# A change to a kernel

A Trainium2 kernel in raw Bass. Each change is traced through the code before it is run; then its result is given, and at the end why.

## The inputs

From the reference program:

~~~python
kernel_name = 'mk_gnn_resnorm_d4_gnn_r8_03eb74'
~~~

The reference program's inputs, by name, type and shape:

~~~text
x: float32 [1250, 1024]
src: int32 [21250]
dst: int32 [21250]
edge_type_8: int32 [21250]
L0_gnn_W: float32 [1024, 1024]
L0_gnn_b: float32 [1024]
L1_gnn_W_self0: float32 [1024, 1024]
L1_gnn_W_neigh0: float32 [1024, 1024]
L1_gnn_b0: float32 [1024]
L1_gnn_W_self1: float32 [1024, 1024]
L1_gnn_W_neigh1: float32 [1024, 1024]
L1_gnn_b1: float32 [1024]
L2_gnn_rms_w: float32 [1024]
L2_gnn_W_down: float32 [1024, 256]
L2_gnn_Wl: float32 [256, 256]
L2_gnn_Wr: float32 [256, 256]
L2_gnn_att: float32 [4, 64]
L2_gnn_W_up: float32 [256, 1024]
L3_gnn_weight: float32 [8, 1024, 1024]
L3_gnn_root: float32 [1024, 1024]
L3_gnn_bias: float32 [1024]
L3_gnn_w_gate: float32 [2048, 1024]
L3_gnn_b_gate: float32 [1024]
~~~

## The kernel

This version passes the check below. Parts that the changes do not touch are left out, as marked.

~~~python
from contextlib import ExitStack
import concourse.bass as bass
from concourse import mybir
F32 = mybir.dt.float32
F32R = mybir.dt.float32r
F16 = mybir.dt.float16
I32 = mybir.dt.int32
ALU = mybir.AluOpType
ACT = mybir.ActivationFunctionType
AX = mybir.AxisListType
N = 1250
D = 1024
NT = 10
EP = 128
ET = 167
E_LAST = 41
NREL = 8
ROWS = [128] * 9 + [98]
# ... lines 19 to 21 left out
TPAD = 1280
RPAD = 10240
LN_EPS = 1e-5
RMS_EPS = 1e-6
# ... lines 26 to 29 left out
NX, NL, NZ, NB, NPT, NA, LAG = 4, 4, 7, 3, 11, 3, 5
# ... lines 31 to 56 left out
        self.h, self.step, self.n, self.at, self.total = h, step, 0, {}, 0
    def tick(self, *key):
        self.n += self.step
        self.at[key] = self.n
        return self.h, self.step
    def __call__(self, *key):
        return self.h, self.at[key] if Signal.counted else self.at.get(key, 0)
    def now(self):
        return self.h, self.n
class Banks:
# ... lines 67 to 79 left out
    def at(self, *key):
        return self.tiles[self.of.get(key, 0)]
    def taken_out(self, signal, *key):
        h, step = signal.tick("bank", *key)
        self.out[key] = signal.now()
        return h, step
# ... lines 86 to 88 left out
    def wait_ge(self, h, v):
        if v > self.seen.get(h, 0):
            self.seen[h] = v
            self.e.wait_ge(h, v)
class Rehearsal:
    def op(self, *a, **k):
        return self
    wait_ge = then_inc = dma_start = indirect_dma_start = matmul = transpose = activation = mul = memset = op
# ... lines 97 to 102 left out
def program(nc, x, xt, src, dst, ety, w0, b0, ws0, wn0, bb0, ws1, wn1, bb1, rmsw, wdown, wl, wr, att, wup, wupt,
            wrel, wslab, root, bias, wgate, bgate, out):
    ctx = ExitStack()
    with ctx:
        def at(name, shape, dt, kb):
            return nc.alloc_sbuf_tensor_at(name, shape, dt, offset=BASE + int(kb * KB))
        def dram(name, shape, dt=F32):
            return nc.dram_tensor(name, shape, dt, kind="Internal").ap()
        T0 = [dram(f"T0_{i}", (TPAD, N)) for i in range(3)]
        TR = dram("TR", (RPAD, N))
        EM = dram("EM", (TPAD, N * 4))
        X1 = dram("X1", (N, D))
# ... lines 115 to 121 stand in the diff
        XL = dram("XL", (N, 256))
        XR = dram("XR", (N, 256))
        UD = dram("UD", (NBR, N, D))
        VD = dram("VD", (NBR, 2, 128, D))
        XD = dram("XD", (2, 128, NT, D), F16)
        UP = dram("UP", (128, 2, 8, 256))
# ... lines 128 to 132 left out
        def landed(name):
            s = Signal(ctx.enter_context(nc.semaphore(name)), 16)
            signals.append(s)
            return s
        P, V, A, G = steps("tensor_done"), steps("vector_done"), steps("scalar_done"), steps("gpsimd_done")
# ... lines 138 to 141 left out
        slab_in, bd_out = [landed(f"slab_in{i}") for i in range(5)], landed("bd_out")
        x_in, x1_out = [landed(f"x_in{i}") for i in range(NX)], [landed(f"x1_out{i}") for i in range(NX)]
        w_in, t_out = [landed(f"w_in{i}") for i in range(2)], [landed(f"t_out{i}") for i in range(5)]
        t_in, h_in = [landed(f"t_in{i}") for i in range(5)], [landed(f"h_in{i}") for i in range(NL)]
        z_in, x2_out = [landed(f"z_in{i}") for i in range(NZ)], [landed(f"x2_out{i}") for i in range(NZ)]
        rf_in, vf_out = [landed(f"rf_in{i}") for i in range(6)], [landed(f"vf_out{i}") for i in range(3)]
        up_in, up_out = landed("up_in"), landed("up_out")
        wd_in, xl_out, ed_out = landed("wd_in"), landed("xl_out"), landed("ed_out")
        w2_in, wut_in = [landed(f"w2_in{i}") for i in range(3)], landed("wut_in")
        xw_out, ww_out = [landed(f"xw_out{i}") for i in range(3)], [landed(f"ww_out{i}") for i in range(2)]
        slab_w, u_out = [landed(f"slab_w{i}") for i in range(6)], [landed(f"u_out{i}") for i in range(NU)]
# ... lines 153 to 159 stand in the diff
        tr_in, w3_in = [landed(f"tr_in{i}") for i in range(NA)], [landed(f"w3_in{i}") for i in range(3)]
        xs_in, out_put = [landed(f"xs_in{i}") for i in range(3)], [landed(f"out_put{i}") for i in range(8)]
        psum = Banks([ctx.enter_context(nc.psum_tensor(f"ps{i}", [128, 512], F32)) for i in range(8)], P.h)
# ... lines 163 to 165 left out
        zero_w = at("zero_w", [128, N], F32, 200.46875)
        bc = at("bc", [128, D], F32, 3)
# ... lines 168 to 173 stand in the diff
        tt = [at(f"tt{i}", [128, 256], F32, 11.75 + i) for i in range(5)]
        trash_i = at("trash_i", [128, 2], I32, 17.5)
# ... lines 176 to 182 left out
        dis = at("dis", [128, 10], F32, 18.03125)
        dinv = at("dinv", [128, 10], F32, 18.09375)
        rms = at("rms", [128, 10], F32, 18.15625)
        t10 = at("t10", [128, 10], F32, 18.21875)
        mvb = at("mvb", [128, NT, 2], F32, 18.28125)
        rsd = at("rsd", [128, NT], F32, 18.375)
        vpe = at("vpe", [128, NT], F32, 18.4375)
# ... lines 190 to 192 left out
        O = 19.5
# ... lines 194 to 231 left out
        ed = at("ed", [128, NT, 4], F32, O + 187.5)
# ... lines 233 to 247 left out
        sc = at("sc", [128, NREL], F32, 17.40625)
        smx = at("smx", [128, NREL + 1], F32, 17.4375)
# ... lines 250 to 256 stand in the diff
        gT = at("gT", [128, 2, N], F32, O + 80)
# ... lines 258 to 264 stand in the diff
        ml16 = at("ml16", [128, 8, 640], F16, mid + 20)
        whl16 = [at(f"whl16{i}", [128, 2, 8, 128], F16, O + (105, 113, 172.25)[i]) for i in range(3)]
# ... lines 267 to 298 left out
        heads = [(i, h) for i in range(NT) for h in range(4)]
# ... lines 300 to 304 left out
        def four(ps, r):
            return ps[:, :].rearrange("p (m c) -> p m c", m=4)[:, :, 0:r]
        def tensor(pe):
# ... lines 308 to 317 left out
            def equal_keys(n, ts):
                ps = psum.take("eq", n, ts[0], n=5)
                w.wait_ge(*V("key"))
                w.wait_ge(*G("const"))
# ... lines 322 to 357 left out
            sum_of(ps[:, 0:256], [(onesf[:, 0:1].broadcast_to([128, 128]), upt[:, k, :]) for k in range(8)]).then_inc(*P.tick("wmean"))
# ... lines 359 to 487 left out
            for g in range(BH):
                tall = TALL[g]
                for m0 in (0, tall // 2):
                    for m in range(m0, m0 + tall // 2):
                        psum.take("u", g, m)
                    for k in range(8):
                        t = sl[(8 * g + k) % NS]
                        w.wait_ge(*V("slab", 8 * g + k))
                        for m in range(m0, m0 + tall // 2):
# ... lines 497 to 510 left out
                            elif m == tall - 1:
                                i.then_inc(*P.tick("slab", 8 * g + k))
                P.at["slab", 8 * g + 7] = P.at["u", g, tall - 1]
# ... lines 514 to 523 stand in the diff
                    turn(ps, [(ps[0:ROWS[k], 128 * m:128 * m + r], pb[s][0:r, 128 * k:128 * k + ROWS[k]], ident[0:r, 0:r])
                              for m, k in enumerate(groups_of(k0))]).then_inc(*P.tick("pt", i, h, k0))
                def weighted_sum(g):
                    i, h = heads[g]
                    r = ROWS[i]
                    if h == 0:
                        psum.take("att", i, b=6 + i % 2)
                        w.wait_ge(*psum.empty("att", i))
                    w.wait_ge(*A("pt", i, h))
                    w.wait_ge(*V("pt", i, h))
                    sum_of(psum.at("att", i)[0:r, 65 * h:65 * h + 65],
                           [(pt[(3 * g + k // 4) % NPT][0:ROWS[k], k % 4, 0:r], xlx[0:ROWS[k], k, h, :])
                            for k in range(NT)]).then_inc(*P.tick("att", i, h))
# ... lines 537 to 697 left out
        def rsqrt(dve, w, y, v, t, *key):
            w.wait_ge(*A("sqrt", *key))
            dve.reciprocal(y, y).then_inc(*V.tick())
            w.wait_ge(*V.now())
            dve.tensor_tensor(t, v, y, ALU.mult).then_inc(*V.tick())
            w.wait_ge(*V.now())
            dve.tensor_tensor(t, t, y, ALU.mult).then_inc(*V.tick())
            w.wait_ge(*V.now())
            dve.tensor_scalar(out=t, in0=t, scalar1=-0.5, scalar2=1.5, op0=ALU.mult, op1=ALU.add).then_inc(*V.tick())
            w.wait_ge(*V.now())
            dve.tensor_tensor(y, y, t, ALU.mult).then_inc(*V.tick("rsqrt", *key))
# ... lines 709 to 719 left out
        def vector(dve):
# ... lines 721 to 762 left out
                dve.tensor_tensor(adr[:, n, s], ef[:, n, s], key[:, n, s], ALU.add).then_inc(*V.tick("adr", n, ts[-1]))
# ... lines 764 to 879 left out
            for d in TURN_D:
                r = ROWS[d]
                for g, (k0, n) in ((0, (0, 4)), (1, (4, 4)), (2, (8, 1)), (2, (9, 1))):
                    o = am[0:ROWS[k0], k0:k0 + n, 128 * d:128 * d + r]
                    if g == 1:
                        w.wait_ge(*P("am", d, g))
                        dve.tensor_copy(o, four(psum.at("am", d, g), r)).then_inc(*psum.taken_out(V, "am", d, g))
                    if k0 <= d < k0 + n:
                        if g == 1:
                            w.wait_ge(*V.now())
                        else:
                            w.wait_ge(*A("am", d, k0))
# ... lines 892 to 894 left out
            w_turn = [0]
            def low_weights(layer, n, q):
                for m in range(2):
# ... lines 898 to 901 left out
                    dve.tensor_tensor(wb[n][:, 1, :, c], wp[a][:, :, :], wb[n][:, 0, :, c].bitcast(F32),
                                      ALU.subtract).then_inc(*V.tick("wp", w_turn[0] - 1))
# ... lines 904 to 912 left out
            def finish_inner(q, i):
# ... lines 914 to 921 left out
                dve.scalar_tensor_tensor(out=tt[a][0:r, :], in0=ps[0:r, 256:512], scalar=dinv[0:r, i:i + 1], in1=tt[a][0:r, :],
                                         op0=ALU.mult, op1=ALU.add).then_inc(*psum.taken_out(V, "so", 0, q, i))
# ... lines 924 to 929 left out
            def finish_outer(q, i):
# ... lines 931 to 940 left out
                dve.scalar_tensor_tensor(out=o, in0=ps[0:r, 256:512], scalar=dinv[0:r, i:i + 1], in1=o, op0=ALU.mult,
                                         op1=ALU.add).then_inc(*psum.taken_out(V, "so", 1, q, i))
# ... lines 943 to 952 left out
            w.wait_ge(*bd_out("bd"))
            for layer in range(2):
# ... lines 955 to 959 left out
                for q in range(4):
# ... lines 961 to 974 left out
                    for i in range(NT):
# ... lines 976 to 979 left out
                        if i == 3 and q < 3:
# ... lines 981 to 988 stand in the diff
                    dve.tensor_tensor(wd[:, :, :], wd[:, :, :], rw[:, :, None].broadcast_to([128, 8, 256]),
                                      ALU.mult).then_inc(*V.tick("wd"))
# ... lines 991 to 1003 stand in the diff
                w.wait_ge(*s("last"))
# ... lines 1005 to 1011 left out
            for i in range(NT):
                r, ps = ROWS[i], psum.at("xlr", i)
                w.wait_ge(*P("xlr", i))
                dve.tensor_scalar(out=xlx[0:r, i, :, 0:64], in0=ps[0:r, 0:256].rearrange("p (h d) -> p h d", h=4),
                                  scalar1=rms[0:r, i:i + 1], scalar2=None, op0=ALU.mult).then_inc(*V.tick())
# ... lines 1017 to 1023 left out
            for i0, i1 in ((0, 5), (5, 9), (9, 10)):
                r, m = ROWS[i0], i1 - i0
                zz_ = zg[0:r, i0:i1, :] if i1 < 10 else zg9[0:r, :, :]
                zf = zz_.rearrange("p m f -> p (m f)")
                w.wait_ge(*V.now())
                for i in range(i0, i1):
                    dve.tensor_tensor(zz_[:, i - i0, :].rearrange("p (h d) -> p h d", h=4), xlx[0:r, i, :, 0:64],
                                      xrn[0:r, i, :].rearrange("p (h d) -> p h d", h=4), ALU.add).then_inc(*V.tick())
                w.wait_ge(*V.now())
                dve.scalar_tensor_tensor(out=zf, in0=zf, scalar=0.2, in1=zf, op0=ALU.mult, op1=ALU.max).then_inc(*V.tick())
# ... lines 1034 to 1044 stand in the diff
                w.wait_ge(*s("last"))
            def beside(n):
                pv, a = psum.at("wat", n)[:, 0:256].rearrange("p (g c) -> p g c", g=2), n % 2
                w.wait_ge(*A("wb_t", n))
                dve.tensor_tensor(wb_t[a][:, 1, :, :], pv, wb_t[a][:, 0, :, :].bitcast(F32), ALU.subtract).then_inc(
                    *psum.taken_out(V, "wat", n))
# ... lines 1051 to 1061 left out
            for b, t0 in enumerate(range(0, ET, NB)):
# ... lines 1063 to 1065 left out
                zl_, zr_, to = gl[a][:, 0:m, :], gr[a][:, 0:m, :], ee[:, t0:t0 + m, :].rearrange("p m h -> p (m h)")
# ... lines 1067 to 1071 left out
                                         op1=ALU.max).then_inc(*V.tick())
                w.wait_ge(*V.now())
# ... lines 1074 to 1080 stand in the diff
                    if SPLIT2[n] == b and n >= 3:
                        low2(n)
# ... lines 1083 to 1087 left out
            dve.tensor_reduce(out=smx[:, 0:NBR], in_=wmx[:, :].rearrange("p (r q) -> p r q", r=NBR), axis=AX.X,
                              op=ALU.max).then_inc(*V.tick())
# ... lines 1090 to 1107 stand in the diff
                w.wait_ge(*P("att", i, 3))
                dve.tensor_scalar(out=rd[0:r, a, :], in0=pv[:, :, 64], scalar1=1e-16, scalar2=None, op0=ALU.add).then_inc(*V.tick())
# ... lines 1110 to 1112 left out
                t = psum.taken_out(V, "att", i)
                V.at["gn", i] = V.n
                dve.tensor_tensor(gn[0:r, i, :].rearrange("p (h d) -> p h d", h=4), pv[:, :, 0:64],
                                  rd[0:r, a, :, None].broadcast_to([r, 4, 64]), ALU.mult).then_inc(*t)
            w.wait_ge(*P("wat", 15))
# ... lines 1118 to 1126 stand in the diff
                if 3 * g + 2 >= NPT:
                    w.wait_ge(*P("att", *heads[(3 * g + 2 - NPT) // 3]))
                dve.tensor_copy(pt[n][0:128, 0:1, 0:r], four(ps, r)[0:128, 0:1]).then_inc(*V.tick())
# ... lines 1130 to 1139 stand in the diff
            V.at["s9",] = V.n
            w.wait_ge(*P("s9"))
            w.wait_ge(*A("s9"))
            w.wait_ge(*A("gT", 9))
            for s in em_in:
# ... lines 1145 to 1174 left out
            dve.tensor_reduce(out=smx[0:NREL, NREL:], in_=psum.at("smx")[0:NREL, 0:128], axis=AX.X, op=ALU.max).then_inc(
# ... lines 1176 to 1181 left out
            for h in range(2):
                for o in range(8):
                    n = 8 * h + o
                    if h == 1 and o == 0:
                        w.wait_ge(*P("sc"))
                        dve.tensor_copy(sc[:, :], psum.at("sc")[:, 0:NREL]).then_inc(*psum.taken_out(V, "sc"))
# ... lines 1188 to 1393 left out
        def scalar(act):
            w = Waits(act)
            def root_of(y, v, vector_step, *key):
                w.wait_ge(*vector_step)
                act.activation(y, v, ACT.Sqrt).then_inc(*A.tick("sqrt", *key))
# ... lines 1399 to 1451 left out
            for i in range(NT):
# ... lines 1453 to 1455 left out
                act.activation(zt[a][0:r, :], zt[a][0:r, :], ACT.Identity, scale=rsd[0:r, i:i + 1],
                               bias=nmr[0:r, i:i + 1]).then_inc(*A.tick("x1", i))
# ... lines 1458 to 1464 left out
            for d in TURN_D:
                r = ROWS[d]
                w.wait_ge(*P("am", d, 0))
                act.activation(am[:, 0:4, 128 * d:128 * d + r], four(psum.at("am", d, 0), r), ACT.Copy).then_inc(
# ... lines 1469 to 1474 left out
                act.activation(am[0:98, 9:10, 128 * d:128 * d + r], four(psum.at("am", d, 2), r)[0:98, 1:2],
                               ACT.Copy).then_inc(*t)
            A.at["am",] = A.n
            w_turn = [0]
            def high_weights(layer, n, q):
                for m in range(2):
                    a = w_turn[0] % 2
                    w.wait_ge(*w_in[a](w_turn[0]))
                    if m == 0:
                        if layer == 0 and q == 0:
                            w.wait_ge(*P("am", 5 if n == 0 else 7, 2))
                            w.wait_ge(*bd_out("bd"))
# ... lines 1487 to 1508 left out
            def normalise_x2(i):
                r, a = ROWS[i], i % NZ
                w.wait_ge(*V("rs2", i))
                act.activation(zl[a][0:r, :], zl[a][0:r, :], ACT.Identity, scale=rsd[0:r, i:i + 1],
                               bias=nmr[0:r, i:i + 1]).then_inc(*A.tick("x2", i))
# ... lines 1514 to 1561 left out
            for i in range(NT):
                turned_rows("x2T", i, True)
# ... lines 1564 to 1572 stand in the diff
                    act.activation(xd[:, o, c0:c0 + cn], psum.at("xd", c, o)[:, 0:cn], ACT.Copy).then_inc(
                        *psum.taken_out(A, "xd", c, o))
# ... lines 1575 to 1581 stand in the diff
                    w.wait_ge(*P("wat", n - 3))
                elif n == 2:
# ... lines 1584 to 1596 left out
            for i in range(NT):
                r, a0 = ROWS[i], 128 * i * (N + 1)
                w.wait_ge(*V("ed", i))
                act.dma_start(diag[a0:a0 + (r - 1) * (N + 1) + 1:N + 1, :], ed[0:r, i, :]).then_inc(*ed_out.tick("last"))
            for s in t_out:
                w.wait_ge(*s("last"))
            def high_slab(q):
                if q < 2:
                    w.wait_ge(*V("ed", 9))
                elif q < 4:
                    w.wait_ge(*xl_out("last"))
                    w.wait_ge(*V("ed", 9))
# ... lines 1609 to 1617 left out
            def put_u(g, m):
# ... lines 1619 to 1625 left out
                act.activation(ue[a][0:rm, :], psum.at("u", g, m)[0:rm, :], ACT.Copy).then_inc(*t)
# ... lines 1627 to 1631 left out
            for n in range(16):
# ... lines 1633 to 1637 left out
                act.activation(wa_t[:, :], psum.at("wa", n)[:, 0:256], ACT.Copy).then_inc(*psum.taken_out(A, "wa", n))
                A.at["wa_t", n] = A.n
                for c, (c0, cn) in enumerate(CH):
# ... lines 1641 to 1644 left out
                    act.activation(xw_t[c][:, 0:cn], psum.at("xw", n, c)[:, 0:cn], ACT.Copy).then_inc(*t)
# ... lines 1646 to 1675 left out
                s.at["last",] = s.n
            act.activation(t10[:, 0:1], onesf[:, 0:1], ACT.Exp).then_inc(*A.tick())
# ... lines 1678 to 1701 stand in the diff
                    w.wait_ge(*P("gT", i - 1))
                    t = psum.taken_out(A, "gT", i - 1)
                    act.activation(gT[:, :, 128 * i - 128:128 * i], psum.at("gT", i - 1)[:, 0:256].rearrange(
                        "p (k c) -> p k c", k=2), ACT.Copy).then_inc(*t)
            w.wait_ge(*P("gT", 9))
            t = psum.taken_out(A, "gT", 9)
            A.at["gT", 9] = A.n
            act.activation(gT[:, :, 1152:1250], psum.at("gT", 9)[:, 0:256].rearrange("p (k c) -> p k c", k=2)[:, :, 0:98],
                           ACT.Copy).then_inc(*t)
# ... lines 1711 to 1724 left out
            def normalise_x3(tiles):
                for q in tiles:
                    r = ROWS[q]
                    w.wait_ge(*V("rs3", q))
                    act.activation(z3[q][0:r, :], z3[q][0:r, :], ACT.Identity, scale=rsd[0:r, q:q + 1],
                                   bias=nmr[0:r, q:q + 1]).then_inc(*A.tick())
# ... lines 1731 to 1743 left out
            for g in range(3):
# ... lines 1745 to 1748 left out
                act.activation(rsb[:, 512 * g:512 * g + u], psum.at("rsb", g)[:, 0:u], ACT.Copy).then_inc(*t)
# ... lines 1750 to 1772 left out
            def load_g(h):
                u = HW[h]
                w.wait_ge(*G("graw", h))
# ... lines 1776 to 1802 left out
            def to_rows(i):
                r, to = ROWS[i], on[i % 2] if i < 5 else on_end[i - 5]
                for j in range(2):
# ... lines 1806 to 1813 left out
                    act.activation(to[0:r, 512 * j:512 * j + 512], psum.at("out", i, j)[0:r, :], ACT.Copy).then_inc(*t)
            def put_out(i0, i1):
                root_of(rsd[:, i0:i1], vpe[:, i0:i1], V("vpe", "rs4", i0), "rs4", i0)
                for i in range(i0, i1):
                    if i % 2:
                        r, to = ROWS[i], on[i % 2] if i < 5 else on_end[i - 5]
                        w.wait_ge(*V("rs4", i0))
                        w.wait_ge(*A.now())
                        act.activation(to[0:r, :], to[0:r, :], ACT.Identity, scale=rsd[0:r, i:i + 1],
                                       bias=nmr[0:r, i:i + 1]).then_inc(*A.tick("outn", i))
# ... lines 1824 to 1847 left out
        def gpsimd(pool):
            w = Waits(pool)
            pool.memset(ei[:, :, :], 0).then_inc(*G.tick("ei"))
            pool.memset(zero_w[:, :], 0.0).then_inc(*G.tick("zero_w"))
            pool.memset(neg[:, :], NEG).then_inc(*G.tick("neg"))
            pool.memset(ident[:, :], 0.0).then_inc(*G.tick("ident"))
            pool.memset(lmask[:, :], 1.0).then_inc(*G.tick("lmask"))
            w.wait_ge(*G("ident"))
            pool.affine_select(out=ident[:, :], in_=ident[:, :], compare_op=ALU.not_equal, fill=1.0, base=0,
                               pattern=[[-1, 128]], channel_multiplier=1).then_inc(*G.tick())
            w.wait_ge(*G("lmask"))
            pool.affine_select(out=lmask[:, :], in_=lmask[:, :], compare_op=ALU.is_gt, fill=0.0, base=0,
                               pattern=[[-1, 128]], channel_multiplier=1).then_inc(*G.tick())
            pool.iota(trash_i[:, 0:1], pattern=[[0, 1]], base=N * N, channel_multiplier=1).then_inc(*G.tick())
            pool.iota(trash_i[:, 1:2], pattern=[[0, 1]], base=NREL * N * N, channel_multiplier=1).then_inc(*G.tick())
            pool.memset(onesf[:, :], 1.0).then_inc(*G.tick("const"))
            w.wait_ge(*V("ef"))
            for n, v in ((1, N), (2, NREL)):
                pool.affine_select(out=ef[:, n, :], in_=ef[:, n, :], compare_op=ALU.is_gt, fill=float(v),
                                   base=ET * (EP - 1) + E_LAST, pattern=[[-1, ET]], channel_multiplier=-ET).then_inc(
# ... lines 1868 to 1873 left out
            for t, n in enumerate(ORDER):
                if n == 0:
                    w.wait_ge(*t0_fill0("t0"))
                else:
                    w.wait_ge(*paced[0]("t0", n))
                    w.wait_ge(*paced[1]("t0", n))
                w.wait_ge(*t0_add[n].now())
                w.wait_ge(*V("adr", 0, min(t // 17 * 17 + 16, ET - 1)))
                add_counts(T0[n], 0, t, TPAD * N - 1).then_inc(*t0_add[n].tick(t))
            for s in t0_add:
# ... lines 1884 to 1893 stand in the diff
                w.wait_ge(*em_put.now())
                pool.indirect_dma_start(
                    out=diag, out_offset=bass.IndirectOffsetOnAxis(ap=adr[:, 0, t:t + 1], axis=0),
                    in_=ee[:, t, :], in_offset=None, bounds_check=TPAD * N - 1, oob_is_err=True).then_inc(*em_put.tick("last"))
            w.wait_ge(*xl_out("last"))
            for t in range(ET):
                a, m = (t // NB) % NG, t % NB
                if t // NB >= NG:
                    w.wait_ge(*V("ee", t // NB - NG))
                for to, table, row in ((gl, XL, 0), (gr, XR, 1)):
                    pool.indirect_dma_start(
                        out=to[a][:, m, :], out_offset=None, in_=table,
                        in_offset=bass.IndirectOffsetOnAxis(ap=ei[:, row, t:t + 1], axis=0)).then_inc(
                        *rows_in[a].tick(t // NB))
                if t >= LAG:
# ... lines 1909 to 1920 stand in the diff
                    w.wait_ge(*V("s9"))
                    w.wait_ge(*A("s9"))
# ... lines 1923 to 1927 left out
            for n in range(16):
# ... lines 1929 to 1932 left out
                pool.tensor_tensor(av, av, rsb[:, 640 * h:640 * h + HW[h]], ALU.mult).then_inc(*G.tick("root", n))
            def load_g(h):
                w.wait_ge(*gd_in("gd", h))
                pool.tensor_tensor(graw[:, :, 0:HW[h]], graw[:, :, 0:HW[h]],
                                   rsb[:, None, 640 * h:640 * h + HW[h]].broadcast_to([128, 2, HW[h]]), ALU.mult).then_inc(
                    *G.tick("graw", h))
            def load_gate(h, o):
# ... lines 1940 to 1948 left out
                pool.tensor_tensor(xa[:, 0:u], xa[:, 0:u], rsb[:, 640 * h:640 * h + u], ALU.mult).then_inc(*G.tick("xs", h, o))
# ... lines 1950 to 1957 left out
        def sync(sp):
            w = Waits(sp)
            def fill(table, value, r0, r1):
                u = value.shape[1]
                n = (r1 - r0) // 128 * (table.shape[1] // u)
                return sp.dma_start(table[r0:r1, :].rearrange("(p a) (b f) -> p (a b) f", p=128, f=u),
                                    value[:, None, :].broadcast_to([128, n, u]), allow_slow_non_contiguous=False)
            def bias_rows(v):
                return sp.dma_start(bc[:, :], v.rearrange("(a n) -> a n", a=1).broadcast_to([128, D]))
            w.wait_ge(*G("ei"))
            for n, a in enumerate((src, dst, ety)):
                whole = ET * (EP - 1)
                sp.dma_start(ei[0:EP - 1, n, :], a[0:whole].rearrange("(p t) -> p t", t=ET)).then_inc(*edges.tick())
                sp.dma_start(ei[EP - 1:EP, n, 0:E_LAST], a[whole:whole + E_LAST].rearrange("(p t) -> p t", p=1)).then_inc(
# ... lines 1972 to 1977 stand in the diff
                if n < 20:
                    i, c = 1 + n // 10, n % 10
                    fill(T0[i], zero_w, 128 * c, 128 * c + 128).then_inc(*s.tick("t0", i))
# ... lines 1981 to 1984 left out
            for c in range(80):
# ... lines 1986 to 1988 left out
                fill(TR, zero_w, 128 * c, 128 * c + 128).then_inc(*f.tick("tr"))
# ... lines 1990 to 1998 left out
            for k in range(NT):
                sp.dma_start(BD[128 * k:128 * k + ROWS[k], :], bp[0:ROWS[k], k, :].bitcast(F32)).then_inc(*bd_out.tick("bd"))
# ... lines 2001 to 2004 left out
            for i in range(NT):
                if i > 0 and i + 3 < NT:
                    w.wait_ge(*P("xT", i - 1, 1))
# ... lines 2008 to 2019 stand in the diff
                    w_turn[0] += 1
# ... lines 2021 to 2072 left out
            for q in range(4):
                for i in range(NT):
                    if q > 0 and i in (1, 4, 7):
                        c = 3 * q - 3 + i // 3
                        w.wait_ge(*G("neg"))
# ... lines 2078 to 2100 left out
            sp.dma_start(rw[:, :], rmsw.rearrange("(k p) -> p k", p=128), allow_slow_non_contiguous=True).then_inc(*wd_in.tick())
# ... lines 2102 to 2139 left out
            for b in range(LAST_B + 1):
# ... lines 2141 to 2148 left out
                for q in range(6, 16 * NBR):
                    if SPLIT_SLAB[q - 6] == b:
# ... lines 2151 to 2181 stand in the diff
                (h, rel), u = HALVES[n], NT * n + k
                c, rk = HW[h], ROWS[k]
# ... lines 2184 to 2187 left out
            def load3(s):
                if s < NW:
                    if s >= 3:
                        w.wait_ge(*V("w3", s - 3))
# ... lines 2192 to 2200 stand in the diff
            w.wait_ge(*V("s9"))
            w.wait_ge(*A("s9"))
            sp.dma_start(GD, gT[:, :, :]).then_inc(*gd_out.tick("gd"))
            sp.dma_start(brel[:, :], bias.rearrange("(k p) -> p k", p=128), allow_slow_non_contiguous=True).then_inc(*bg_in.tick())
            sp.dma_start(bg[:, :], bgate.rearrange("(k p) -> p k", p=128), allow_slow_non_contiguous=True).then_inc(*bg_in.tick("bg"))
# ... lines 2206 to 2341 left out
~~~

## The check

Each version is built for the chip and then run in the instruction-level simulator with its race detector on. The run must end, and the outputs must be finite and agree with the reference within bounds. A version can fail by a data race, a semaphore race, a deadlock, NaN or inf, wrong values, a read of memory that it has not written, or a refusal by the build. The simulator fills memory that was never written with NaN and refuses most reads of bytes that still belong to an earlier tile.

## Change 1, to the kernel above

~~~diff
--- before.py
+++ after.py
@@ -115,7 +115,7 @@
         X2 = dram("X2", (N, D))
         HD = dram("HD", (N, D))
         ZD = dram("ZD", (N, D))
-        BD = dram("BD", (N, N))
+        BD = dram("BD", (TPAD, N))
         XW = dram("XW", (2, 8, 128, N))
         WW = dram("WW", (2, 8, 128, 2, 2, 128))
         GD = dram("GD", (128, 2, N))
@@ -153,7 +153,8 @@
         u_in, v_in, xd_out, xd_in = [landed(f"u_in{i}") for i in range(4)], landed("v_in"), landed("xd_out"), landed("xd_in")
         xd_first = [landed(f"xd_first{i}") for i in range(2)]
         rows_in, em_put = [landed(f"rows_in{i}") for i in range(NG)], landed("em_put")
-        em_in, bd_in = [landed(f"em_in{i}") for i in range(2)], [landed(f"bd_in{i}") for i in range(2)]
+        dg_in = landed("dg_in")
+        em_in, cg_in = [landed(f"em_in{i}") for i in range(3)], landed("cg_in")
         wu_in, x2_in, bg_in, acc_in = landed("wu_in"), landed("x2_in"), landed("bg_in"), landed("acc_in")
         sx_in = landed("sx_in")
         ws_in, gd_out, gd_in = [landed(f"ws_in{i}") for i in range(6)], landed("gd_out"), landed("gd_in")
@@ -168,6 +169,8 @@
         ei = at("ei", [EP, 3, ET], I32, 7)
         cnt = at("cnt", [EP, 2, ET], F32, 9)
         adr = at("adr", [EP, 2, ET], I32, 10.375)
+        cg = at("cg", [EP, ET], F32, 9)
+        dg = at("dg", [128, NT], F32, 17.96875)
         ef = at("ef", [EP, 3, ET], F32, 11.75)
         key = at("key", [EP, 2, ET], F32, 13.75)
         dup = at("dup", [EP, 2, ET], F32, 15.125)
@@ -250,7 +253,10 @@
         gl = [at(f"gl{i}", [EP, NB, 256], F32, O + 129 + NB * i) for i in range(NG)]
         gr = [at(f"gr{i}", [EP, NB, 256], F32, O + 139 + NB * i) for i in range(NG)]
         ee = at("ee", [EP, ET, 4], F32, O + 184.5)
-        eb = [at(f"eb{i}", [128, N, 4], F32, O + 19.75 * i) for i in range(2)]
+        eb = [at(f"eb{i}", [128, N, 4], F32, O + (0, 19.75, 90)[i]) for i in range(3)]
+        m1 = at("m1", [128, 625, 4], F32, O + 110)
+        m2 = at("m2", [128, 313, 4], F32, O + 119.875)
+        m3 = at("m3", [128, 157, 4], F32, O + 124.875)
         pb = [at(f"pb{i}", [128, N], F32, O + 40 + 4.90625 * i) for i in range(6)]
         pt = [at(f"pt{i}", [128, 4, 128], F32, O + 128 + 2 * i) for i in range(NPT)]
         gn = at("gn", [128, NT, 256], F32, O + 160.25)
@@ -258,7 +264,6 @@
         wu = at("wu", [128, 2, D], F32, O + 180.25)
         mx = at("mx", [128, 2, 4], F32, O + 69.5)
         rd = at("rd", [128, 2, 4], F32, O + 69.5625)
-        nb = [at(f"nb{i}", [128, N], F32, 1 + 5 * i) for i in range(2)]
         z3 = [at(f"z3{i}", [128, D], F32, O + 4 * i) for i in range(NT)]
         back, mid = (O + 40, O) if NBR % 2 == 0 else (O, O + 40)
         mh16 = at("mh16", [128, 8, 640], F16, mid)
@@ -514,10 +519,7 @@
             P.at["s8",] = P.n
             for g, (i, h) in enumerate(heads):
                 r, s = ROWS[i], (4 * i + h) % 6
-                if h < 3:
-                    w.wait_ge(*G("weighed", i, h))
-                else:
-                    w.wait_ge(*V("weighed", i, h))
+                w.wait_ge(*A("exp", i, h))
                 for k0 in range(3):
                     ps = psum.take("pt", i, h, k0, n=6)
                     w.wait_ge(*psum.empty("pt", i, h, k0))
@@ -981,8 +983,18 @@
                             low_weights(layer, 0, q + 1)
                     if q < 3:
                         low_weights(layer, 1, q + 1)
+            w.wait_ge(*V.now())
+            dve.tensor_tensor(t10[:, :], rsd[:, :], rsd[:, :], ALU.mult).then_inc(*V.tick())
+            w.wait_ge(*V.now())
+            dve.tensor_tensor(t10[:, :], t10[:, :], mvb[:, :, 1], ALU.mult).then_inc(*V.tick())
+            w.wait_ge(*V.now())
+            dve.tensor_scalar(out=vpe[:, :], in0=t10[:, :], scalar1=RMS_EPS, scalar2=None, op0=ALU.add).then_inc(*V.tick("rmsv"))
             for i in range(NT):
                 turned_rows("x2T", i)
+                if i == 5:
+                    rsqrt(dve, w, rms[:, :], vpe[:, :], t10[:, :], "rms")
+                    w.wait_ge(*cg_in("cg"))
+                    dve.tensor_scalar(out=cg[:, :], in0=cg[:, :], scalar1=1.0, scalar2=None, op0=ALU.max).then_inc(*V.tick("cg"))
                 if i == 3:
                     w.wait_ge(*wd_in("atb"))
                     w.wait_ge(*P("so", 1, 3, 9))
@@ -991,13 +1003,6 @@
                     w.wait_ge(*A("wds"))
                     dve.tensor_tensor(wds[:, 1, :, :], wd[:, :, :], wds[:, 0, :, :].bitcast(F32),
                                       ALU.subtract).then_inc(*V.tick("wds"))
-            w.wait_ge(*V.now())
-            dve.tensor_tensor(t10[:, :], rsd[:, :], rsd[:, :], ALU.mult).then_inc(*V.tick())
-            w.wait_ge(*V.now())
-            dve.tensor_tensor(t10[:, :], t10[:, :], mvb[:, :, 1], ALU.mult).then_inc(*V.tick())
-            w.wait_ge(*V.now())
-            dve.tensor_scalar(out=vpe[:, :], in0=t10[:, :], scalar1=RMS_EPS, scalar2=None, op0=ALU.add).then_inc(*V.tick("rmsv"))
-            rsqrt(dve, w, rms[:, :], vpe[:, :], t10[:, :], "rms")
             w.wait_ge(*V.now())
             w.wait_ge(*P("x2T", 9, 1))
             for s in x2_out:
@@ -1034,11 +1039,15 @@
                 w.wait_ge(*V.now())
                 dve.tensor_tensor(zz_, zz_, atb[0:r, None, :].broadcast_to([r, m, 256]), ALU.mult).then_inc(*V.tick())
                 w.wait_ge(*V.now())
+                dve.tensor_reduce(out=ed[0:r, i0:i1, :].rearrange("p m h -> p (m h)"),
+                                  in_=zz_.rearrange("p m (h d) -> p (m h) d", h=4), axis=AX.X, op=ALU.add).then_inc(*V.tick())
+                w.wait_ge(*V.now())
+                w.wait_ge(*A("dg"))
                 t = V.tick("ed")
                 for i in range(i0, i1):
                     V.at["ed", i] = V.n
-                dve.tensor_reduce(out=ed[0:r, i0:i1, :].rearrange("p m h -> p (m h)"),
-                                  in_=zz_.rearrange("p m (h d) -> p (m h) d", h=4), axis=AX.X, op=ALU.add).then_inc(*t)
+                dve.tensor_tensor(ed[0:r, i0:i1, :], ed[0:r, i0:i1, :], dg[0:r, i0:i1, None].broadcast_to([r, m, 4]),
+                                  ALU.add).then_inc(*t)
             low2(2)
             dve.memset(ones_h[:, :], 1.0).then_inc(*V.tick("ones_h"))
             for s in (*t_out, *t_in):
@@ -1074,7 +1083,11 @@
                 dve.tensor_tensor(zl_, zr_, atb[0:EP, None, :].broadcast_to([EP, m, 256]), ALU.mult).then_inc(*V.tick())
                 w.wait_ge(*V.now())
                 dve.tensor_reduce(out=to, in_=zl_.rearrange("p m (h d) -> p (m h) d", h=4), axis=AX.X,
-                                  op=ALU.add).then_inc(*V.tick("ee", b))
+                                  op=ALU.add).then_inc(*V.tick())
+                w.wait_ge(*V.now())
+                w.wait_ge(*A("cg"))
+                dve.tensor_tensor(ee[:, t0:t0 + m, :], ee[:, t0:t0 + m, :], cg[:, t0:t0 + m, None].broadcast_to([EP, m, 4]),
+                                  ALU.add).then_inc(*V.tick("ee", b))
                 for n in range(16):
                     if SPLIT_WA[n] == b:
                         beside(n)
@@ -1090,18 +1103,28 @@
             dve.tensor_reduce(out=smx[:, NBR:NREL], in_=wmx2[:, :].rearrange("p (r q) -> p r q", q=16), axis=AX.X,
                               op=ALU.max).then_inc(*V.tick("smx"))
             V.at["s8",] = V.n
-            def maxima(i, h):
+            def maxima0(h):
+                r = ROWS[0]
+                w.wait_ge(*em_in[0](0))
+                dve.tensor_reduce(out=mx[0:r, 0, h:h + 1], in_=eb[0][0:r, :, h], axis=AX.X, op=ALU.max,
+                                  negate=True).then_inc(*V.tick("mx", 0, h))
+            def maxima(i):
                 r, a = ROWS[i], i % 2
-                w.wait_ge(*em_in[a](i))
+                w.wait_ge(*em_in[i % 3](i))
+                w.wait_ge(*V.now())
+                dve.tensor_tensor(m1[0:r, :, :], eb[i % 3][0:r, 0:625, :], eb[i % 3][0:r, 625:1250, :], ALU.max).then_inc(*V.tick())
+                w.wait_ge(*V.now())
+                dve.tensor_tensor(m2[0:r, :, :], m1[0:r, 0:313, :], m1[0:r, 312:625, :], ALU.max).then_inc(*V.tick())
+                w.wait_ge(*V.now())
+                dve.tensor_tensor(m3[0:r, :, :], m2[0:r, 0:157, :], m2[0:r, 156:313, :], ALU.max).then_inc(*V.tick())
+                w.wait_ge(*V.now())
                 if i >= 2:
                     w.wait_ge(*A("exp", i - 2, 3))
-                dve.tensor_reduce(out=mx[0:r, a, h:h + 1], in_=eb[a][0:r, :, h], axis=AX.X, op=ALU.max,
-                                  negate=True).then_inc(*V.tick("mx", i, h))
-            def weigh_late(i):
-                r, a, n = ROWS[i], i % 2, (4 * i + 3) % 6
-                w.wait_ge(*A("exp", i, 3))
-                w.wait_ge(*bd_in[a](i))
-                dve.tensor_tensor(pb[n][0:r, :], pb[n][0:r, :], nb[a][0:r, :], ALU.mult).then_inc(*V.tick("weighed", i, 3))
+                t = V.tick("mx", i, 0)
+                for h in range(4):
+                    V.at["mx", i, h] = V.n
+                dve.tensor_reduce(out=mx[0:r, a, :], in_=m3[0:r, :, :].rearrange("p s h -> p h s"), axis=AX.X, op=ALU.max,
+                                  negate=True).then_inc(*t)
             def normalise(i):
                 r, a = ROWS[i], i % 2
                 pv = psum.at("att", i)[0:r, 0:260].rearrange("p (h c) -> p h c", h=4)
@@ -1118,9 +1141,14 @@
             for s in (xl_out, ed_out, *xw_out, *ww_out):
                 w.wait_ge(*s("last"))
             for h in range(4):
-                maxima(0, h)
+                maxima0(h)
             for g, (i, h) in enumerate(heads):
                 r = ROWS[i]
+                n = (3 * g + 1) % NPT
+                w.wait_ge(*P("pt", i, h, 1))
+                if 3 * g + 1 >= NPT:
+                    w.wait_ge(*P("att", *heads[(3 * g + 1 - NPT) // 3]))
+                dve.tensor_copy(pt[n][:, :, 0:r], four(psum.at("pt", i, h, 1), r)).then_inc(*psum.taken_out(V, "pt", i, h, 1))
                 n = (3 * g + 2) % NPT
                 ps = psum.at("pt", i, h, 2)
                 w.wait_ge(*P("pt", i, h, 2))
@@ -1130,10 +1158,8 @@
                 t = psum.taken_out(V, "pt", i, h, 2)
                 V.at["pt", i, h] = V.n
                 dve.tensor_copy(pt[n][0:98, 1:2, 0:r], four(ps, r)[0:98, 1:2]).then_inc(*t)
-                if h == 1:
-                    weigh_late(i)
-                if i + 1 < NT:
-                    maxima(i + 1, h)
+                if i + 1 < NT and h == 0:
+                    maxima(i + 1)
                 if h == 2 and i > 0:
                     normalise(i - 1)
             normalise(9)
@@ -1564,9 +1590,16 @@
                 if i + NZ < NT:
                     w.wait_ge(*z_in[i]("z", i + NZ))
                     normalise_x2(i + NZ)
+                if i == 1:
+                    root_of(rms[:, :], vpe[:, :], V("rmsv"), "rms")
                 if i == 3:
                     w.wait_ge(*V("wd"))
                     copy(wds[:, 0, :, :], wd[:, :, :], "wds")
+                if i == 7:
+                    w.wait_ge(*dg_in("dg"))
+                    act.activation(dg[:, :], dg[:, :], ACT.Ln).then_inc(*A.tick("dg"))
+                    w.wait_ge(*V("cg"))
+                    act.activation(cg[:, :], cg[:, :], ACT.Ln).then_inc(*A.tick("cg"))
                 for c, o in {6: ((0, 0), (0, 1), (1, 0), (1, 1)), 9: ((2, 0), (2, 1))}.get(i, ()):
                     c0, cn = CH[c]
                     w.wait_ge(*P("xd", c, o))
@@ -1575,7 +1608,6 @@
             A.at["xd",] = A.n
             for s in x2_out:
                 s.at["last",] = s.n
-            root_of(rms[:, :], vpe[:, :], V("rmsv"), "rms")
             def high2(n):
                 w.wait_ge(*w2_in[n % 3](n))
                 if n >= 3:
@@ -1678,24 +1710,25 @@
             A.at["s8",] = A.n
             def exponentials(i, h):
                 r, a, n = ROWS[i], i % 2, (4 * i + h) % 6
-                w.wait_ge(*em_in[a](i))
+                w.wait_ge(*em_in[i % 3](i))
                 w.wait_ge(*V("mx", i, h))
                 if 4 * i + h >= 6:
                     w.wait_ge(*P("pt", *heads[4 * i + h - 6], 2))
-                act.activation(pb[n][0:r, :], eb[a][0:r, :, h], ACT.Exp, bias=mx[0:r, a, h:h + 1]).then_inc(*A.tick("exp", i, h))
+                if h % 2:
+                    w.wait_ge(*G("apart", i, h))
+                act.activation(pb[n][0:r, :], pb[n][0:r, :] if h % 2 else eb[i % 3][0:r, :, h], ACT.Exp, bias=mx[0:r, a, h:h + 1]).then_inc(*A.tick("exp", i, h))
             w.wait_ge(*V("ee", LAST_B))
             for h in range(3):
                 exponentials(0, h)
             for g, (i, h) in enumerate(heads):
                 r = ROWS[i]
-                for k0 in range(2):
-                    n = (3 * g + k0) % NPT
-                    w.wait_ge(*P("pt", i, h, k0))
-                    if 3 * g + k0 >= NPT:
-                        w.wait_ge(*P("att", *heads[(3 * g + k0 - NPT) // 3]))
-                    t = psum.taken_out(A, "pt", i, h, k0)
-                    A.at["pt", i, h] = A.n
-                    act.activation(pt[n][:, :, 0:r], four(psum.at("pt", i, h, k0), r), ACT.Copy).then_inc(*t)
+                n = 3 * g % NPT
+                w.wait_ge(*P("pt", i, h, 0))
+                if 3 * g >= NPT:
+                    w.wait_ge(*P("att", *heads[(3 * g - NPT) // 3]))
+                t = psum.taken_out(A, "pt", i, h, 0)
+                A.at["pt", i, h] = A.n
+                act.activation(pt[n][:, :, 0:r], four(psum.at("pt", i, h, 0), r), ACT.Copy).then_inc(*t)
                 if g + 3 < len(heads):
                     exponentials(*heads[g + 3])
                 if h == 3 and i > 0:
@@ -1884,10 +1917,18 @@
                 s.at["last",] = s.n
             for f in tr_fill:
                 w.wait_ge(*f("tr"))
+            def times(t):
+                w.wait_ge(*bd_out("bd"))
+                pool.indirect_dma_start(
+                    out=cg[:, t:t + 1], out_offset=None, in_=BD.rearrange("a b -> (a b)").rearrange("(c d) -> c d", d=1),
+                    in_offset=bass.IndirectOffsetOnAxis(ap=adr[:, 0, t:t + 1], axis=0)).then_inc(*cg_in.tick("cg"))
             for t in range(ET):
                 w.wait_ge(*tr_add.now())
                 w.wait_ge(*V("adr", 1, min(t // 34 * 34 + 33, ET - 1)))
                 add_counts(TR, 1, t, RPAD * N - 1).then_inc(*tr_add.tick("last"))
+                for c in range(*((t - 20, t - 19) if t < 147 else (2 * t - 167, 2 * t - 165))):
+                    if c >= 0:
+                        times(c)
             def put_logits(t):
                 w.wait_ge(*V("ee", t // NB))
                 w.wait_ge(*ed_out("last"))
@@ -1909,12 +1950,13 @@
                     put_logits(t - LAG)
             for t in range(ET - LAG, ET):
                 put_logits(t)
-            for i, h in heads:
-                if h < 3:
-                    r, a, n = ROWS[i], i % 2, (4 * i + h) % 6
-                    w.wait_ge(*A("exp", i, h))
-                    w.wait_ge(*bd_in[a](i))
-                    pool.tensor_tensor(pb[n][0:r, :], pb[n][0:r, :], nb[a][0:r, :], ALU.mult).then_inc(*G.tick("weighed", i, h))
+            for g, (i, h) in enumerate(heads):
+                if h % 2:
+                    r = ROWS[i]
+                    w.wait_ge(*em_in[i % 3](i))
+                    if g >= 6:
+                        w.wait_ge(*P("pt", *heads[g - 6], 2))
+                    pool.tensor_copy(pb[g % 6][0:r, :], eb[i % 3][0:r, :, h]).then_inc(*G.tick("apart", i, h))
             for n in range(16):
                 if n == 0:
                     w.wait_ge(*P("s9"))
@@ -1972,6 +2014,7 @@
                     *edges.tick("edges"))
             w.wait_ge(*G("zero_w"))
             fill(T0[0], zero_w, 0, TPAD).then_inc(*t0_fill0.tick("t0"))
+            sp.dma_start(BD[N:N + 1, :], zero_w[0:1, :]).then_inc(*bd_out.tick())
             for n in range(36):
                 s = paced[n % 2]
                 w.wait_ge(*s.now())
@@ -2008,12 +2051,20 @@
                     w.wait_ge(*x1_out[(i - 1) % NX](i - 1))
                     load_x(i + 3)
             w_turn = [0]
+            def load_loops():
+                w.wait_ge(*V("rsqrt", "dis"))
+                for i in range(NT):
+                    a0, r = 128 * i * (N + 1), ROWS[i]
+                    sp.dma_start(dg[0:r, i:i + 1], BD.rearrange("a b -> (a b)").rearrange("(c d) -> c d", d=1)[
+                        a0:a0 + (r - 1) * (N + 1) + 1:N + 1, :], allow_slow_non_contiguous=True).then_inc(*dg_in.tick("dg"))
             def load_weights(layer, n, q):
                 for m in range(2):
                     a = w_turn[0] % 2
                     if w_turn[0] < 2:
                         w.wait_ge(*P("am", 9, 2))
                         w.wait_ge(*bd_out("bd"))
+                        if w_turn[0] == 0:
+                            load_loops()
                     else:
                         w.wait_ge(*V("wp", w_turn[0] - 2))
                     sp.dma_start(wp[a][:, :, :], sage_weights[layer][n][2 * q + m]).then_inc(*w_in[a].tick(w_turn[0]))
@@ -2151,31 +2202,22 @@
                         load_slab(q)
                 load_piece(PIECES[b][-1] + 1)
             def load_logits(i):
-                r, a = ROWS[i], i % 2
-                if i >= 2:
-                    w.wait_ge(*A("exp", i - 2, 3))
+                r, a = ROWS[i], i % 3
+                if i >= 3:
+                    w.wait_ge(*A("exp", i - 3, 3))
                 sp.dma_start(eb[a][0:r, :, :], EM[128 * i:128 * i + r, :].rearrange("p (s h) -> p s h", h=4)).then_inc(
                     *em_in[a].tick(i))
-            def load_counts_of(i):
-                r, a = ROWS[i], i % 2
-                if i >= 2:
-                    w.wait_ge(*G("weighed", i - 2, 2))
-                    w.wait_ge(*V("weighed", i - 2, 3))
-                sp.dma_start(nb[a][0:r, :], BD[128 * i:128 * i + r, :]).then_inc(*bd_in[a].tick(i))
             w.wait_ge(*P("s8"))
             w.wait_ge(*V("s8"))
             w.wait_ge(*A("s8"))
             for s in (xl_out, ed_out, *xw_out, *ww_out, *u_out):
                 w.wait_ge(*s("last"))
             w.wait_ge(*em_put("last"))
-            for i in range(2):
+            for i in range(3):
                 load_logits(i)
-            for i in range(2):
-                load_counts_of(i)
             sp.dma_start(wu[:, :, :], wup.rearrange("(k p) n -> p k n", p=128)).then_inc(*wu_in.tick("wu"))
-            for i in range(2, NT):
+            for i in range(3, NT):
                 load_logits(i)
-                load_counts_of(i)
             for s in em_in:
                 s.at["last",] = s.n
             def load_tr(n, k):
@@ -2192,9 +2234,11 @@
                     else:
                         w.wait_ge(*P("y3", NBR - 1, 9, 1))
                     sp.dma_start(wraw[s % 3][:, :, :], tiles3[s]).then_inc(*w3_in[s % 3].tick(s))
-            w.wait_ge(*A("exp", 8, 3))
-            for i in range(NT):
-                if i == 4:
+            w.wait_ge(*A("exp", 7, 3))
+            for i in (5, 6, 7, 8, 9, 0, 1, 2, 3, 4):
+                if i == 9:
+                    w.wait_ge(*A("exp", 8, 3))
+                elif i == 0:
                     w.wait_ge(*A("exp", 9, 3))
                 sp.dma_start(z3[i][0:ROWS[i], :], X2[128 * i:128 * i + ROWS[i], :]).then_inc(*x2_in.tick("x2"))
             w.wait_ge(*P("s9"))
~~~

### Trace

1. Hunks in order.
- BD grows from N to 1280 rows.
- `bd_in` is replaced by `dg_in` and `cg_in`; `em_in` has three semaphores.
- `cg` is placed at 9, `dg` at 17.96875.
- `eb` has three buffers, `m1`/`m2`/`m3` are new, and `nb` goes.
- PE waits on `A("exp")` instead of the "weighed" steps.
- The rms chain moves into and ahead of the x2T loop; `cg` is clamped there.
- `ed` and `ee` gain an add of log counts.
- Maxima become a tree; `weigh_late` goes; the Vector engine copies pt part 1.
- The Scalar engine takes the sqrt at i == 1 and two Ln at i == 7.
- Odd heads are exponentiated in place in `pb`.
- The pool gathers `times(c)` and copies "apart".
- Sync zeroes BD row N, loads the diagonal and reorders the z3 loads.

2. Gather coverage. For t < 147 the range is (t-20, t-19): t=20 gives c=0, t=146 gives 126. For t=147 it is (127, 129), giving 127 and 128; for t=166 it is (165, 167). All 167 columns are gathered, each on 128 partitions.

3. Do padded addresses read unwritten BD? `trash_i[:, 0]` is N*N + p, p up to 127, and padded edges carry destination 1250, so they start at 1250*1250 with source 0 from `memset(ei, 0)`. All lie in row N, zeroed by the new DMA from `zero_w`, after `G("zero_w")`. That DMA ticks `bd_out`, and every printed waiter asks for the key "bd", whose last value counts all eleven DMAs (176). The gathered 0 becomes 1 by the max, and Ln gives 0.

4. `cg` aliases `cnt[:, 0, :]` (668 B from 9 KB, ending at 9.65). TR adds use index 1, bytes 668 to 1335, disjoint. T0 adds read index 0; `times` waits on `bd_out("bd")`, which follows bp and thus completed T0 tables. `adr` at 10.375 is untouched. Closed as far as the printed chain reaches.

5. Can the pool's new wait on BD deadlock? It occurs at TR step t=20. Sync issues the TR fills and the BD stores without a printed wait on TR adds, and `adr` 1 is made in the key phase. No cycle appears.

6. `dg`: 40 B from 17.96875 to 18.0078, below `dis` at 18.03125. Names in lines 176-182 are left out. The DMAs write `dg[0:98, 9]` for the last tile, yet Ln reads `dg[:, :]`, so partitions 98-127 of column 9 have no write under this name. The spacing of 0.0625 between the neighbouring [128, 10] tensors and the wait on `V("rsqrt", "dis")` suggest that an earlier degree tensor occupies these bytes. Its declaration is left out, so it cannot be confirmed. Only rows 0:98 of that column reach `ed`, so the values cannot alter the result; a fault would need a NaN or an infinity in the unused rows.

7. Ln ordering. Scalar at i == 7 waits `dg_in("dg")`, all ten loads, then `V("cg")`, ticked at Vector i == 5. Vector at i == 5 waits for the sqrt taken at Scalar i == 1, which needs `V("rmsv")`, ticked before Vector's loop. Vector at i == 3 waits `A("wds")` from Scalar i == 3. No edge goes backwards. `vpe` and `t10` have no other printed writer between rmsv and the rsqrt. Each same-engine read of these two has `V.now()` before it, needed since the Trainium skill (VectorE: DVE Perf Modes) says the DRAIN does not protect read-after-write.

8. Numbers. Old: exp(l - max) * count. New: exp(l + ln count - max'). Numerator and sum are scaled alike, so the softmax is unchanged. Absent pairs keep NEG and give zero. The diagonal uses the same BD values as the former multiplier, and a duplicate self edge scatters the same sum.

9. Space. `eb` is 20000 B = 19.53 KB: 0-19.53, 19.75-39.28, 90-109.53. `m1` is 10000 B, 110-119.77; `m2` 5008 B, 119.875-124.77; `m3` 2512 B, 124.875-127.33; `pt` starts at 128. `gT` ends at 89.77. `pb` covers 40-69.41. `xlx` is 10400 B, its place left out; the gap from 150 (end of `pt`) to 160.25 (`gn`) fits it exactly. `whl16` at 105 and 113 is for the later phase.

10. Tree. 0:625 with 625:1250; 0:313 with 312:625 (313 each); 0:157 with 156:313 (157 each). All entries are covered, with overlaps harmless for max. Each level waits on `V.now()`, and `mx` slot i%2 waits on exp(i-2, 3).

11. Buffer reuse. `load_logits(3)` waits exp(0,3), which followed `G("apart", 0, 3)` and `V("mx", 0, 3)`, covering pool, Vector and Scalar readers. Tile 9 waits exp(6,3). Pool's g=7 copy into pb[1] waits `P("pt", heads[1], 2)`; for g=1 the `em_in` wait follows the s8 waits.

12. Transposes. Part 1 moves to Vector with `taken_out(V, ...)`, so the next taker of the bank waits on Vector. Slot (3g+1)%11 waits head (3g-10)//3: g=4 gives 0, right for index 2. `V("pt", i, h)` is ticked by the later part-2 copy and covers part 1; `A("pt")` covers part 0. Scalar at g=4i+1 needs the maxima from Vector at g=4i, which needs only PE work for head 4i: no cycle.

13. z3. z3[5] to z3[9] lie in 20-40, over `eb[1]`, whose last tile is 7: the exp(7,3) wait suffices. z3[0] to z3[4] lie in 0-20, over `eb[0]` with last tile 9, and wait exp(9,3). `x2_in("x2")` is the total of all ten.

14. The Pool copy is SBUF to SBUF, legal for that engine. The odd exponential in place reads and writes identical addresses after the pool tick.

15. Weighing. The riskiest access is Ln over the unloaded `dg` rows; the line that appears to close it is the wait on `V("rsqrt", "dis")`, pointing to an aliased, already written degree tensor. Next comes the left-out occupancy of 90-128. Everything else closes on printed lines, so the forecast is a pass.

Verdict before the run: it passes the check (chance of passing: 76 in 100).

### Result

The version read memory that it had not written, or went out of bounds.

~~~text
RuntimeError: Attempt to read data for sbuf tensor dg_58 (id: 15) accessed memory that's potentially conflicting with
  - deg_74 (line 108, 
~~~

## Trying a fix

Step 6 found it: the refused read of `dg_58` is the Ln over `dg[:, :]`. Partitions 98-127 of column 9 never get a `dg` write and still belong to `deg_74`, likely the suspected earlier tensor. The message is cut after line 108. Only loaded rows may be read.

~~~diff
--- before.py
+++ after.py
@@ -1598,5 +1598,6 @@
                 if i == 7:
                     w.wait_ge(*dg_in("dg"))
-                    act.activation(dg[:, :], dg[:, :], ACT.Ln).then_inc(*A.tick("dg"))
+                    act.activation(dg[:, 0:9], dg[:, 0:9], ACT.Ln).then_inc(*A.tick())
+                    act.activation(dg[0:98, 9:10], dg[0:98, 9:10], ACT.Ln).then_inc(*A.tick("dg"))
                     w.wait_ge(*V("cg"))
                     act.activation(cg[:, :], cg[:, :], ACT.Ln).then_inc(*A.tick("cg"))
~~~

Both Ln calls now read exactly what the ten DMAs wrote: 128 rows of columns 0 to 8 and 98 rows of column 9. The key "dg" sits on the later call, so `A("dg")` counts both. The extra Scalar step is counted by `A.tick()` and moves no space. The remaining risk is a fault that the early stop hid, in the 90-128 KB area, the new gathers or the three-buffer pipeline; a pass is still likelier. Chance of passing: 80 in 100.

The patched version passed the check.

The run confirms that the read of `dg` outside its loaded rows was what stopped the build or run; the patched version was not run on a chip. The patch cures it: the read itself is gone, at the price of one more Scalar instruction. "never get a `dg` write" holds only up to the Ln, whose whole-tile output would have written them. The message names `deg_74` as the conflicting tensor; that it is the degree tensor suspected in step 6 remains an inference, since its declaration is in left-out lines.

## Why change 1 failed

The rule is the check's own: it "refuses most reads of bytes that still belong to an earlier tile", whatever the bytes hold, and this Ln made such a read. Before the change the counts came through `nb[a][0:r, :]`, loaded and multiplied over the same `r` rows, so no unloaded row was read.

A chip would likely be unharmed (not run). Every printed consumer takes `dg[0:r, i0:i1, None]` with r = 98 for tile 9, and the Vector engine works per partition, so the stale rows' logarithms reach nothing.

The trace in hindsight. Step 6 found the exact 30 partitions. It then asked only whether a NaN or an infinity could arise, and step 15 took a write by the earlier tensor as enough. Either explanation, never written or another tensor's, makes the read a fault under this check. The wait on `V("rsqrt", "dis")` orders the DMAs after earlier work; it does not hand over the bytes. The patched version leaves that wait as it was and narrows only the Ln.

Step 2 counted correctly: t = 146 gives c = 126, t = 147 gives 127 and 128, and t = 166 gives 165 and 166 from `range(165, 167)`, so all 167 columns are gathered. Step 12 is wrong that the maxima at g=4i need "only PE work for head 4i": `maxima(i + 1)` also waits for its `em_in` load and, from i = 1, for `A("exp", i - 1, 3)`. That exponential is issued earlier in the Scalar order, so its conclusion of no cycle stands. Step 9 placed `xlx` in a gap by fit alone, which the printed lines do not show, and the fit is not exact: 10400 B is 10.16 KB and the gap is 10.25 KB.

To carry over. When a tensor is loaded by `ROWS[i]`, whether over an older tensor or over memory never written, compare the partitions written under the new name with those each whole-tile operation reads. In this checker, for most reads, bytes last written under the old name do not count, even if the result there is discarded.
